# A change to a kernel

A Trainium2 kernel in raw Bass. Each change is traced through the code before it is run; then its result is given, and at the end why.

## The inputs

From the reference program:

~~~python
kernel_name = 'mk_seq_preln_d1_jaxref_r8_246a9d'
~~~

The reference program's inputs, by name, type and shape:

~~~text
L0_attn_x: float32 [4, 256, 256]
L0_attn_w_attn: float32 [256, 768]
L0_attn_b_attn: float32 [768]
L0_attn_w_proj: float32 [256, 256]
L0_attn_b_proj: float32 [256]
L0_ffn_router_w: float32 [64, 256]
L0_ffn_w1: float32 [64, 96, 256]
L0_ffn_v1: float32 [64, 96, 256]
L0_ffn_w2: float32 [64, 96, 256]
~~~

## The kernel

This version passes the check below. Parts that the changes do not touch are left out, as marked.

~~~python
from contextlib import ExitStack
import concourse.bass as bass
from concourse import mybir
F32 = mybir.dt.float32
BF16 = mybir.dt.bfloat16
F16 = mybir.dt.float16
U32 = mybir.dt.uint32
ALU = mybir.AluOpType
ACT = mybir.ActivationFunctionType
AX = mybir.AxisListType
P = 128
B, T, C = 4, 256, 256
H, D = 16, 16
E, TOPK, F, CAP = 64, 8, 96, 32
KC = C // P
HT = T // P
NT = B * HT
HG = 8
NU = B * H // HG
PARTS = [(0, 0), (0, 1), (1, 0), (1, 1), (0, 2), (2, 0)]
KP = D * len(PARTS)
EPS = 1e-5
SCALE = D ** -0.5
MASKED = -1e30
EG = P // CAP
NG = E // EG
ROW = C + E
NTOK = B * T
W2S = 9
PIECES = 6
STP = 3
WARM_UP = 13
LAST_STEP = 2 * (B - 1) + 8
N_PACK = 1 + len(PARTS) + sum(pq > pk for pq, pk in PARTS)
ATTN_CONSTS = 6
MOE_CONSTS = 5
SPREAD = [2, 3, 0]
def misc_schedule():
    use = {}
    for s in range(LAST_STEP + 1):
        for b in range(B):
            if s == 2 * b + 7:
                use["logits", b] = len(use)
        if 1 <= s <= NU:
            use["negmax", s - 1] = len(use)
        for b in range(B):
            if s == 2 * b + 5:
                use["proj", b] = len(use)
        for b in range(B):
            if s == 2 * b + 6:
                use["xt", b] = len(use)
    return use
def build(nc, x, wqk, bqk, wv, bv, wproj, bproj, rwt, w13, w2, out):
    with ExitStack() as ctx:
        ent = ctx.enter_context
        def sb(name, shape, dt):
            return ent(nc.sbuf_tensor(name, shape, dt))
        def sem(name):
            return ent(nc.semaphore(name))
        x_sb = sb("x_sb", [P, NT, C], F32)
        rows = sb("rows", [P, NT, ROW], F32)
        id32 = sb("id32", [P, P], F32)
        id16 = sb("id16", [P, P], BF16)
        causal = sb("causal", [P, P], BF16)
        before = sb("before", [P, 7, P], BF16)
        ones = sb("ones", [P, 4 * P], BF16)
        spread = sb("spread", [E, NG, P], BF16)
        tokid = sb("tokid", [P, NTOK], F16)
        w_proj = sb("w_proj", [P, KC, C], F32)
        w_rt = sb("w_rt", [P, KC, E], F32)
        b_v = sb("b_v", [P, C], F32)
        b_proj = sb("b_proj", [P, C], F32)
        b_qk = sb("b_qk", [P, 4], F32)
        stats = sb("stats", [P, B, HT, 6], F32)
        mv = sb("mv", [P, B, HT, 2], F32)
        ve = sb("ve", [P, B, HT], F32)
        rstd = sb("rstd", [P, B, HT], F32)
        mhalf = sb("mhalf", [P, HT], F32)
        sel = sb("sel", [P, NT, E], BF16)
        slot_c = sb("slot_c", [P, 2], F32)
# ... lines 81 to 85 left out
        m8 = sb("m8", [P, NT, 8], F32)
        negm = sb("negm", [P, HT], F32)
        wsum = sb("wsum", [P, HT], F32)
        wrec = sb("wrec", [P, HT], F32)
        lg = sb("lg", [P, HT, E], F32)
        lr = sb("lr", [P, HT, E], F32)
        ee = sb("ee", [P, HT, E], F32)
        nm = sb("nm", [P, 2, HT, HG], F32)
        nmp = sb("nmp", [P, 2, HT, 2, HG], BF16)
# ... lines 95 to 103 left out
        def place(name, shape, dt, offset=None):
            n = size[dt]
            for d in shape[1:]:
                n *= d
            n = (n + 31) // 32 * 32
            if offset is None:
                offset = at[0]
                at[0] += n
                assert at[0] <= top, (name, at[0], top)
            return nc.alloc_sbuf_tensor_at(name, shape, dt, offset=offset)
# ... lines 114 to 126 left out
        pt_at = at[0]
        pt = place("pt", [P, 2 * STP, 1024], F32)
        xn = nc.alloc_sbuf_tensor_at("xn", [P, B, HT, C], F32, offset=pt_at)
        a_at = at[0]
# ... lines 131 to 161 left out
        xrow = nc.dram_tensor("xrow", [NTOK, ROW], F32, kind="Internal").ap()
        ps = [ent(nc.psum_tensor(f"pair{n}", [P, 1024], F32)) for n in range(4)]
        def bank(n):
            return ps[n // 2][:, (n % 2) * 512:(n % 2) * 512 + 512]
# ... lines 166 to 172 left out
        qk_ps, v_ps = sem("qk_ps"), sem("v_ps")
        h_ready, r_ready, m_ready, l_ready, v_ready = (sem("h_ready"), sem("r_ready"), sem("m_ready"),
                                                       sem("l_ready"), sem("v_ready"))
        packed = [sem(f"packed{b}") for b in range(B)]
        xb_ready = sem("xb_ready")
        s_ps, max_done = sem("s_ps"), sem("max_done")
# ... lines 179 to 183 left out
        var2_ready, rstd2_ready, xn2_ready = sem("var2_ready"), sem("rstd2_ready"), sem("xn2_ready")
        negm_ready, e_ready, sel_ready, rows_ready = (sem("negm_ready"), sem("e_ready"), sem("sel_ready"),
                                                      sem("rows_ready"))
        rows_out = [sem(f"rows_out{b}") for b in range(B)]
# ... lines 188 to 200 left out
        MISC = misc_schedule()
        misc = bank(7)
        N_SMALL = 4 * 16
# ... lines 204 to 207 left out
        def _(sp):
            def load_w13(g):
                sp.dma_start(w13_sb[g][:, :, :, :], w13[g]).then_inc(w13_in[g], 16)
            def load_w2(g):
                sp.dma_start(w2_sb[g % W2S][:, :, :], w2[g]).then_inc(w2_in[g], 16)
            def load_x(b):
                sp.dma_start(x_sb[:, b::B, :], x[b].rearrange("(h p) c -> p h c", p=P)).then_inc(x_in[b], 16)
# ... lines 215 to 220 left out
            sp.dma_start(b_proj[:, :], bproj.partition_broadcast(P)).then_inc(small_in, 16)
            load_x(2)
            load_x(3)
            sp.dma_start(w_proj[:, :, :], wproj.rearrange("(k p) n -> p k n", p=P)).then_inc(small_in, 16)
            sp.dma_start(w_rt[:, :, :], rwt.rearrange("(k p) n -> p k n", p=P)).then_inc(small_in, 16)
            sp.wait_ge(ones_ready, 1)
            for b in range(B):
                sp.dma_start(pack[b][KP:KP + 2, :, 1, :, :].rearrange("r h g t -> r h (g t)"),
                             ones[0:2 * HG, :]).then_inc(packed[b], 16)
            for b in range(B):
                pair = spl[:, b % 2, :, :]
                for n, (pq, pk) in enumerate(PARTS):
                    if n == 0:
                        sp.wait_ge(h_ready, 4 * (b + 1))
                    if n == 1:
                        sp.wait_ge(m_ready, b + 1)
                    if n == 4:
                        sp.wait_ge(l_ready, b + 1)
                    dst = pack[b][n * D:(n + 1) * D, :, :, :, :]
                    iq, ik = 2 * pq, 2 * pk + 1
                    if ik > iq:
                        sp.dma_start(dst.rearrange("d h a g t -> d h (a g t)"),
                                     pair[:, iq:ik + 1:ik - iq, :]).then_inc(packed[b], 16)
                    else:
                        sp.dma_start(dst[:, :, 0, :, :].rearrange("d h g t -> d h (g t)"),
                                     pair[:, iq, :]).then_inc(packed[b], 16)
                        sp.dma_start(dst[:, :, 1, :, :].rearrange("d h g t -> d h (g t)"),
                                     pair[:, ik, :]).then_inc(packed[b], 16)
                if b < 3:
                    load_w13(b)
            for b in range(B):
                sp.wait_ge(packed[b], 16 * N_PACK)
            sp.wait_ge(l_ready, B)
            sp.wait_ge(v_ready, 4 * B)
            late = list(range(3, 8))
            for s in range(1, LAST_STEP + 2):
                if s <= NU:
                    u = s - 1
                    sp.wait_ge(misc_free, MISC["negmax", u] + 1)
                    sp.dma_start(pack[u // 2][KP:KP + 2, :, 0, u % 2, :], nmt[:, u % 2, :])\
                      .then_inc(negrow_in[u % 2], 16)
                if late:
                    load_w13(late.pop(0))
                    if not late:
                        load_w2(0)
                for b in range(B):
                    if s == 2 * b + 4:
                        sp.wait_ge(st_ps, STP * (2 * b + 2))
                        load_w13(8 + 2 * b)
                        load_w13(9 + 2 * b)
                        load_w2(1 + b)
                    if s == 2 * b + 9:
                        sp.wait_ge(rows_ready, b + 1)
                        sp.dma_start(xrow.rearrange("(h s b) c -> b s h c", b=B, h=HT)[b],
                                     rows[:, b::B, :]).then_inc(rows_out[b], 16)
                if s == LAST_STEP:
                    sp.wait_ge(pv_ps, NU)
                    for n in range(5, W2S):
                        load_w2(n)
            for g in range(W2S, NG):
                sp.wait_ge(down_ps, g - W2S + 1)
                load_w2(g)
            for n in range(B):
                sp.wait_ge(fin_ready, n + 1)
                for t in range(2 * n, 2 * n + 2):
                    b, half = t % B, t // B
                    sp.dma_start(out[b, half * P:(half + 1) * P, :], x_sb[:, t, :]).then_inc(out_done, 16)
            sp.wait_ge(out_done, 16 * NT)
        @block.gpsimd
        def _(pool):
            steps = [0]
            def link(ins):
                steps[0] += 1
                ins.then_inc(pool_step, 1)
                pool.wait_ge(pool_step, steps[0])
            link(pool.memset(id32[:, :], 0.0))
            pool.affine_select(out=id32[:, :], in_=id32[:, :], compare_op=ALU.not_equal, fill=1.0, base=0,
                               pattern=[[-1, P]], channel_multiplier=1).then_inc(id_ready, 1)
            link(pool.memset(mhalf[:, :], -0.5))
            def pow_rstd(b, ready, done):
                pool.wait_ge(ready, b + 1)
                pool.tensor_tensor(out=rstd[:, b, :], in0=ve[:, b, :], in1=mhalf[:, :],
                                   op=ALU.pow).then_inc(done, 1)
# ... lines 304 to 307 left out
            for b in range(B):
                pool.wait_ge(m_ready, b + 1)
                if b >= 2:
                    pool.wait_ge(packed[b - 2], 16 * N_PACK)
                pool.tensor_tensor(out=spl[:, b % 2, 4:6, :].rearrange("p a n -> p (a n)"),
                                   in0=res[:, b % 2, :, :].rearrange("p m t -> p (m t)"),
                                   in1=spl[:, b % 2, 2:4, :].rearrange("p a n -> p (a n)"),
                                   op=ALU.subtract).then_inc(l_ready, 1)
                if b == 0:
                    pow_rstd(B - 1, var_ready, rstd_ready)
# ... lines 318 to 338 left out
            pool.affine_select(out=before[:, 3:7, :], in_=before[:, 3:7, :], compare_op=ALU.is_ge, fill=0.0, base=0,
                               pattern=[[0, 4], [1, P]], channel_multiplier=-1).then_inc(moe_const, 1)
            def causal_zero(n):
                pool.wait_ge(exp_done, n + 1)
                buf, j = n % (2 * STP), n % STP
                v = pt[:, buf, :].rearrange("p (h t) -> p h t", t=T if j < 2 else P)[:, :, 0:P]
                pool.affine_select(out=v, in_=v, compare_op=ALU.is_ge, fill=0.0, base=0,
                                   pattern=[[0, 4 if j < 2 else 8], [1, P]], channel_multiplier=-1)\
                    .then_inc(causal_done, 1)
            def moe_consts(part):
                if part == 0:
                    link(pool.memset(spread[:, :, :], 0.0))
                    pool.affine_select(out=spread[:, :, :].rearrange("e g (q c) -> e g q c", q=EG),
                                       in_=spread[:, :, :].rearrange("e g (q c) -> e g q c", q=EG),
                                       compare_op=ALU.not_equal, fill=1.0, base=0,
                                       pattern=[[-EG, NG], [-1, EG], [0, CAP]], channel_multiplier=1)\
                        .then_inc(moe_const, 1)
                elif part == 1:
                    pool.iota(tokid[:, :].rearrange("p (h b s) -> p h b s", h=HT, b=B),
                              pattern=[[P * B, HT], [1, B], [B, P]], base=0, channel_multiplier=0,
                              allow_small_or_imprecise_dtypes=True).then_inc(moe_const, 1)
                elif part == 2:
                    link(pool.memset(eq4[:, :], 1.0))
                    link(pool.affine_select(out=eq4[:, :], in_=eq4[:, :], compare_op=ALU.is_ge, fill=0.0, base=0,
                                            pattern=[[-CAP, EG]], channel_multiplier=1))
                    link(pool.affine_select(out=eq4[:, :], in_=eq4[:, :], compare_op=ALU.is_ge, fill=0.0,
                                            base=CAP - 1, pattern=[[CAP, EG]], channel_multiplier=-1))
                    link(pool.iota(pc[:, :], pattern=[[-CAP, EG]], base=0, channel_multiplier=1,
                                   allow_small_or_imprecise_dtypes=True))
                    pool.tensor_tensor(out=pc[:, :], in0=pc[:, :], in1=eq4[:, :], op=ALU.mult)\
                        .then_inc(moe_const, 1)
            for s in range(LAST_STEP + 1):
                if 2 <= s < NU + 2:
                    for j in range(STP):
                        causal_zero(STP * (s - 2) + j)
                if s < 3:
                    moe_consts(s)
                for b in range(B):
                    if s == 2 * b + 5:
                        pow_rstd(b, var2_ready, rstd2_ready)
            def gather(g):
                if g % 4 == 0:
                    pool.wait_ge(tok_ready, g // 4 + 1)
                if g == 0:
                    for b in range(B):
                        pool.wait_ge(rows_out[b], 16)
                if g >= 4:
                    pool.wait_ge(xg_ps, g - 3)
                    pool.wait_ge(gate_ready, g - 3)
                pool.indirect_dma_start(out=grow[:, g % 4, :], out_offset=None, in_=xrow,
                                        in_offset=bass.IndirectOffsetOnAxis(ap=tok_i[:, g:g + 1], axis=0))\
                    .then_inc(row_in[g % 4], 16)
            for g in range(NG):
                gather(g)
        @block.scalar
        def _(act):
            def copy_xt(b):
                act.wait_ge(xt_ps, b + 1)
                if b >= 2:
                    act.wait_ge(v_ps, b - 1)
                act.activation(xnt[:, b % 2, :, :].rearrange("p k t -> p (k t)"), bank(b % 2),
                               ACT.Copy).then_inc(xt_ready, 1)
            copy_xt(0)
            act.wait_ge(scaled, 2)
            for b in range(B):
                act.wait_ge(qk_ps, b + 1)
                if b >= 2:
                    act.wait_ge(packed[b - 2], 16 * N_PACK)
                for m in range(4):
                    act.activation(spl[:, b % 2, m // 2, (m % 2) * T:(m % 2 + 1) * T],
                                   ps[1 + b % 2][:, m * T:(m + 1) * T], ACT.Identity,
                                   bias=b_qk[:, m:m + 1]).then_inc(h_ready, 1)
                if b + 1 < B:
                    copy_xt(b + 1)
                act.wait_ge(r_ready, 4 * (b + 1))
                act.activation(spl[:, b % 2, 2:4, :].rearrange("p a n -> p (a n)"),
                               res[:, b % 2, :, :].rearrange("p m t -> p (m t)"), ACT.Copy).then_inc(m_ready, 1)
            def exp_piece(n):
                act.wait_ge(st_ps, n + 1)
                if n >= 2 * STP:
                    act.wait_ge(pv_ps, n // STP - 1)
                act.activation(pt[:, n % (2 * STP), :], ps[1 + n % 2][:, :], ACT.Exp).then_inc(exp_done, 1)
            for s in range(LAST_STEP + 1):
                for b in range(B):
                    if s == 2 * b + 8:
                        act.wait_ge(negm_ready, b + 1)
                        for t in range(HT):
                            act.activation(ee[:, t, :], lg[:, t, :], ACT.Exp,
                                           bias=negm[:, t:t + 1]).then_inc(e_ready, 1)
                for b in range(B):
                    if s == 2 * b + 7:
                        act.wait_ge(misc_ps, MISC["logits", b] + 1)
                        if b:
                            act.wait_ge(sel_ready, b)
                            act.wait_ge(e_ready, HT * b)
                        act.activation(lg[:, :, :].rearrange("p t e -> p (t e)"), misc[:, 0:HT * E],
                                       ACT.Copy).then_inc(misc_free, 1)
                if 2 <= s < NU + 2:
                    exp_piece(STP * (s - 2))
                if 1 <= s <= NU:
                    u = s - 1
                    act.wait_ge(misc_ps, MISC["negmax", u] + 1)
                    if u >= 2:
                        act.wait_ge(negrow_in[u % 2], 16 * (u // 2))
                    act.activation(nmt[:, u % 2, :], misc[0:2 * HG, 0:P].bitcast(BF16), ACT.Copy)\
                        .then_inc(misc_free, 1)
                if 2 <= s < NU + 2:
                    exp_piece(STP * (s - 2) + 1)
                    exp_piece(STP * (s - 2) + 2)
                for b in range(B):
                    if s == 2 * b + 6:
                        act.wait_ge(misc_ps, MISC["xt", b] + 1)
                        act.activation(xt2[:, :, :].rearrange("p k t -> p (k t)"), misc[:, :],
                                       ACT.Copy).then_inc(misc_free, 1)
            act.wait_ge(slotc_ready, 1)
            for g in range(1, NG, 2):
                act.wait_ge(spread_ps, g + 1)
                if g > 1:
                    act.wait_ge(count_act, g // 2)
                act.activation(junk[:, 1, :], ps[SPREAD[g % 3]][:, :], ACT.Sign, bias=slot_c[:, 1:2], scale=-1.0,
                               accum_out=tok_n[:, g:g + 1]).then_inc(count_act, 1)
            for g in range(NG):
                act.wait_ge(up_ps, g + 1)
                if g:
                    act.wait_ge(hh_ready, g)
                act.activation(sil[:, :], bank(5)[:, 0:F], ACT.Silu).then_inc(sil_ready, 1)
                act.wait_ge(ht_ps, g + 1)
                if g >= 2:
                    act.wait_ge(down_ps, g - 1)
                act.activation(ht[:, g % 2, :], bank(6)[0:F, 0:P], ACT.Copy).then_inc(ht_ready, 1)
                act.wait_ge(down_ps, g + 1)
                act.wait_ge(gate_ready, g + 1)
                if g >= 2:
                    act.wait_ge(comb_ps, g - 1)
                act.activation(y3[:, g % 2, 0, :], bank(7)[:, 0:C], ACT.Copy,
                               scale=gate[:, g:g + 1]).then_inc(yh_ready, 1)
        @block.tensor
        def _(pe):
            def transpose_x(b):
                pe.wait_ge(xn_ready, HT * (b + 1))
                if b == 0:
                    pe.wait_ge(id_ready, 1)
                if b >= 2:
                    pe.wait_ge(xt_ready, b - 1)
                for t in range(HT):
                    for k in range(KC):
                        mm = pe.transpose(bank(b % 2)[:, k * T + t * P:k * T + (t + 1) * P],
                                          xn[:, b, t, k * P:(k + 1) * P], id32[:, :])
                mm.then_inc(xt_ps, 1)
            def qk(b):
                pe.wait_ge(xt_ready, b + 1)
                if b == 0:
                    pe.wait_ge(scaled, 2)
                if b >= 2:
                    pe.wait_ge(r_ready, 4 * (b - 1))
                for m in range(4):
                    for k in range(KC):
                        mm = pe.matmul(ps[1 + b % 2][:, m * T:(m + 1) * T], w_qk[:, k, m * P:(m + 1) * P],
                                       xnt[:, b % 2, k, :], start=(k == 0), stop=(k == KC - 1))
                mm.then_inc(qk_ps, 1)
            def v(b):
                if b == 0:
                    pe.wait_ge(wv_in, 16)
                if b >= 2:
                    pe.wait_ge(v_ready, 4 * (b - 1))
                for t in range(HT):
                    for k in range(KC):
                        mm = pe.matmul(bank(6 + b % 2)[:, t * C:(t + 1) * C], xnt[:, b % 2, k, t * P:(t + 1) * P],
                                       w_v[:, k, :], start=(k == 0), stop=(k == KC - 1))
                mm.then_inc(v_ps, 1)
            pe.wait_ge(ones_ready, 1)
            for n in range(WARM_UP):
                pe.matmul(bank(7), ones[:, 0:P], ones[:, :], start=True, stop=True)
            transpose_x(0)
            for b in range(B):
# ... lines 514 to 516 left out
                v(b)
            def scores(u, p):
                b, g, n = u // 2, u % 2, PIECES * u + p
                if n == 0:
                    pe.wait_ge(attn_const, ATTN_CONSTS)
                    pe.wait_ge(xt_ready, B)
                if p == 0 and g == 0:
                    pe.wait_ge(packed[b], 16 * N_PACK)
                if n >= 2:
                    pe.wait_ge(max_done, n - 1)
                nh, w, qt = (4, P, 0) if p < 2 else (2, T, 1)
                h0 = 4 * p if p < 2 else 2 * (p - 2)
                o = bank(p % 2).rearrange("q (h k) -> q h k", k=w)
                pe.matmul(o[:, :, w - P:w], id16[:, :], causal[:, :].unsqueeze(1).to_broadcast([P, nh, P]),
                          start=True, stop=False, skip_group_check=True)
                for h in range(nh):
                    mm = pe.matmul(o[:, h, :], q_of(b, g, h0 + h, qt * P, (qt + 1) * P, KP),
                                   k_of(b, g, h0 + h, 0, w, KP), start=False, stop=(h == nh - 1),
                                   skip_group_check=True)
                mm.then_inc(s_ps, 1)
            def negmax(u):
                pe.wait_ge(nmp_ready, u + 1)
                misc_wait("negmax", u)
                o = misc[0:2 * HG, 0:P].bitcast(BF16)
                for t in range(HT):
                    mm = pe.transpose(o[:, t * P:(t + 1) * P],
                                      nmp[:, u % 2, t, :, :].rearrange("p a h -> p (a h)"), id16[:, :])
                mm.then_inc(misc_ps, 1)
            def misc_wait(kind, n):
                if MISC[kind, n]:
                    pe.wait_ge(misc_free, MISC[kind, n])
                else:
                    pe.wait_ge(v_ready, 4 * B)
            def scores_t(u, j):
                b, g, n = u // 2, u % 2, STP * u + j
                if j == 0:
                    pe.wait_ge(negrow_in[u % 2], 16 * (u // 2 + 1))
                if n == 0:
                    pe.wait_ge(r_ready, 4 * B)
                    pe.wait_ge(h_ready, 4 * B)
                if n >= 2:
                    pe.wait_ge(exp_done, n - 1)
                o = ps[1 + n % 2]
                if j < 2:
                    for h in range(4):
                        mm = pe.matmul(o[:, h * T:(h + 1) * T], k_of(b, g, 4 * j + h, 0, P, KP + 2),
                                       q_of(b, g, 4 * j + h, 0, T, KP + 2), start=True, stop=True)
                else:
                    for h in range(HG):
                        mm = pe.matmul(o[:, h * P:(h + 1) * P], k_of(b, g, h, P, T, KP + 2),
                                       q_of(b, g, h, P, T, KP + 2), start=True, stop=True)
                mm.then_inc(st_ps, 1)
            def pv(u, sums):
                b, g = u // 2, u % 2
                if not sums:
                    pe.wait_ge(causal_done, STP * (u + 1))
                    if u == 0:
                        pe.wait_ge(v_ready, 4 * B)
                    else:
                        pe.wait_ge(yt_ready, u)
                c0 = T if sums else 0
                for par in range(2):
                    for kt in range(HT):
                        for q in range(4):
                            h = 2 * q + par
                            w = oz[:, par, :] if sums else vz[:, kt * B + b, HG * g + h, :]
                            buf = STP * u + (h // 4 if kt == 0 else 2)
                            n = T if kt == 0 else P
                            hh0 = (h % 4 if kt == 0 else h) * n
                            mm = pe.matmul(bank(6)[32 * q:32 * q + 32, c0 + kt * P:c0 + T], w,
                                           pt[:, buf % (2 * STP), hh0:hh0 + n],
                                           start=(par == 0 and kt == 0 and not sums), stop=(par == 1 and kt == 1),
                                           skip_group_check=True)
                if sums:
                    mm.then_inc(pv_ps, 1)
            def project(b):
                pe.wait_ge(yt_ready, 2 * b + 2)
                misc_wait("proj", b)
                for t in range(HT):
                    for k in range(KC):
                        mm = pe.matmul(misc[:, t * C:(t + 1) * C], y_t[:, b % 2, k, t * P:(t + 1) * P],
                                       w_proj[:, k, :], start=(k == 0), stop=(k == KC - 1))
                mm.then_inc(misc_ps, 1)
            def transpose_xn2(b):
                pe.wait_ge(xn2_ready, HT * (b + 1))
                misc_wait("xt", b)
                for t in range(HT):
                    for k in range(KC):
                        mm = pe.transpose(misc[:, k * T + t * P:k * T + (t + 1) * P],
                                          rows[:, t * B + b, k * P:(k + 1) * P], id32[:, :])
                mm.then_inc(misc_ps, 1)
            def logits(b):
                misc_wait("logits", b)
                for t in range(HT):
                    for k in range(KC):
                        mm = pe.matmul(misc[:, t * E:(t + 1) * E], xt2[:, k, t * P:(t + 1) * P], w_rt[:, k, :],
                                       start=(k == 0), stop=(k == KC - 1))
                mm.then_inc(misc_ps, 1)
            for s in range(LAST_STEP + 1):
                live = s < NU
                if live:
                    scores(s, 0)
                    scores(s, 1)
                for b in range(B):
                    if s == 2 * b + 7:
                        logits(b)
                if 2 <= s < NU + 2:
                    scores_t(s - 2, 0)
                if 1 <= s <= NU:
                    negmax(s - 1)
                if live:
                    scores(s, 2)
                if 3 <= s < NU + 3:
                    pv(s - 3, False)
                if live:
                    scores(s, 3)
                for b in range(B):
                    if s == 2 * b + 5:
                        project(b)
                if 2 <= s < NU + 2:
                    scores_t(s - 2, 1)
                if live:
                    scores(s, 4)
                if 3 <= s < NU + 3:
                    pv(s - 3, True)
                if live:
                    scores(s, 5)
                for b in range(B):
                    if s == 2 * b + 6:
                        transpose_xn2(b)
                if 2 <= s < NU + 2:
                    scores_t(s - 2, 2)
            pe.wait_ge(sel_ready, B)
            pe.wait_ge(moe_const, MOE_CONSTS)
            pe.wait_ge(exp_done, STP * NU)
            for half in range(HT):
                srcs = [(t, ones[:, :]) for t in range(B * half)]
                srcs += [(half * B + b, before[:, 3 - b:7 - b, :].rearrange("p a t -> p (a t)")) for b in range(B)]
                for n, (t, r) in enumerate(srcs):
                    mm = pe.matmul(bank(2 + half)[0:E, :], sel[:, t, :], r, start=(n == 0), stop=(n == len(srcs) - 1))
                mm.then_inc(cum_ps, 1)
            pe.wait_ge(cumc_ready, HT)
            pe.wait_ge(misc_free, len(MISC))
            for g in range(NG):
                if g >= 3:
                    if (g - 3) % 2 == 0:
                        pe.wait_ge(count_dve, (g - 3) // 2 + 1)
                    else:
                        pe.wait_ge(count_act, (g - 3) // 2 + 1)
                for half in range(HT):
                    mm = pe.matmul(ps[SPREAD[g % 3]][:, half * 512:(half + 1) * 512], spread[:, g, :],
                                   cumc[:, half * 512:(half + 1) * 512], start=True, stop=True)
                mm.then_inc(spread_ps, 1)
            pe.wait_ge(count_dve, NG // 2)
            pe.wait_ge(count_act, NG // 2)
            def transpose_rows(g):
                pe.wait_ge(row_in[g % 4], 16 * (g // 4 + 1))
                if g:
                    pe.wait_ge(xg_ready, g)
                for k in range(KC):
                    mm = pe.transpose(bank(4)[:, k * P:(k + 1) * P], grow[:, g % 4, k * P:(k + 1) * P], id32[:, :])
                mm.then_inc(xg_ps, 1)
            def combine(g, n):
# ... lines 680 to 686 left out
                for t in range(NT):
                    mm = pe.matmul(bank(t // 2)[:, (t % 2) * C:(t % 2 + 1) * C], onehot[:, g % 2, t * P:(t + 1) * P],
                                   y3[:, g % 2, n, :], start=(g == 0 and n == 0 and t % 2 == 0),
                                   stop=(g == NG - 1 and n == 2), skip_group_check=True)
                    if n == 2 and (t == NT - 1 or (g == NG - 1 and t % 2)):
                        mm.then_inc(comb_ps, 1)
            transpose_rows(0)
            for g in range(NG + 1):
# ... lines 695 to 716 left out
                if g < NG:
# ... lines 718 to 721 left out
                    for q in range(EG):
                        mm = pe.matmul(bank(7)[q * CAP:(q + 1) * CAP, 0:C], ht[:, g % 2, q * CAP:(q + 1) * CAP],
                                       w2_sb[g % W2S][:, q, :], start=True, stop=True)
                    mm.then_inc(down_ps, 1)
                if g:
                    combine(g - 1, 2)
        @block.vector
        def _(dve):
            steps = [0]
            def link(ins):
                steps[0] += 1
                ins.then_inc(dve_step, 1)
                dve.wait_ge(dve_step, steps[0])
            def moments(b):
                for t in range(HT):
                    ins = dve.bn_stats(stats[:, b, t, :], x_sb[:, t * B + b, :])
                    if t == HT - 1:
                        link(ins)
                for t in range(HT):
                    ins = dve.bn_aggr(mv[:, b, t, :], stats[:, b, t, :])
                    if t == HT - 1:
                        link(ins)
                return dve.tensor_scalar(ve[:, b, :], mv[:, b, :, 1], EPS, None, ALU.add)
            def moments1(b):
                dve.wait_ge(x_in[b], 16)
                moments(b).then_inc(var_ready, 1)
            def norm1(b):
                dve.wait_ge(rstd_ready, b + 1)
                for t in range(HT):
                    dve.tensor_scalar(xn[:, b, t, :], x_sb[:, t * B + b, :], mv[:, b, t, 0:1],
                                      rstd[:, b, t:t + 1], ALU.subtract, ALU.mult).then_inc(xn_ready, 1)
# ... lines 753 to 763 left out
            for b in range(B):
                if b >= 2:
                    dve.wait_ge(l_ready, b - 1)
                for m in range(4):
                    dve.wait_ge(h_ready, 4 * b + 2 * (m // 2) + 2)
# ... lines 769 to 776 left out
                for t in range(HT):
                    for par in range(2):
                        pv_in = bank(6 + b % 2)[:, t * C:(t + 1) * C].rearrange("p (h a d) -> p h a d", a=2, d=D)
                        bias = b_v[:, :].rearrange("p (h a d) -> p h a d", a=2, d=D)
                        dve.tensor_tensor(vz[:, t * B + b, par::2, par * D:(par + 1) * D], pv_in[:, :, par, :],
                                          bias[:, :, par, :], ALU.add).then_inc(v_ready, 1)
                if b == 0:
                    moments1(3)
                    norm1(3)
            def row_max(u, p):
                n = PIECES * u + p
                dve.wait_ge(s_ps, n + 1)
                w, qt = (P, 0) if p < 2 else (T, 1)
                h0, nh = (4 * p, 4) if p < 2 else (2 * (p - 2), 2)
                dve.tensor_reduce(nm[:, u % 2, qt, h0:h0 + nh], bank(p % 2).rearrange("q (h k) -> q h k", k=w),
                                  AX.X, ALU.max, negate=True).then_inc(max_done, 1)
            def negmax_parts(u):
                dve.wait_ge(max_done, PIECES * (u + 1))
                if u >= 2:
                    dve.wait_ge(misc_ps, MISC["negmax", u - 2] + 1)
                link(dve.tensor_copy(nmp[:, u % 2, :, 0, :], nm[:, u % 2, :, :]))
                dve.tensor_tensor(nmp[:, u % 2, :, 1, :], nm[:, u % 2, :, :], nmp[:, u % 2, :, 0, :],
                                  ALU.subtract).then_inc(nmp_ready, 1)
            def normalise(u):
                b, g = u // 2, u % 2
                dve.wait_ge(pv_ps, u + 1)
                if b >= 2 and g == 0:
                    dve.wait_ge(misc_ps, MISC["proj", b - 2] + 1)
                link(dve.reciprocal(rden[:, :], bank(6)[:, T:2 * T]))
                dve.tensor_tensor(y_t[:, b % 2, g, :], bank(6)[:, 0:T], rden[:, :], ALU.mult).then_inc(yt_ready, 1)
            def residual_norm2(b):
                dve.wait_ge(misc_ps, MISC["proj", b] + 1)
                dve.wait_ge(xb_ready, HT * (b + 1))
                dve.tensor_tensor(x_sb[:, b::B, :], misc.rearrange("p (t c) -> p t c", t=HT), x_sb[:, b::B, :],
                                  ALU.add).then_inc(misc_free, 1)
                dve.wait_ge(misc_free, MISC["proj", b] + 1)
                moments(b).then_inc(var2_ready, 1)
                dve.wait_ge(rstd2_ready, b + 1)
                for t in range(HT):
                    dve.tensor_scalar(rows[:, t * B + b, 0:C], x_sb[:, t * B + b, :], mv[:, b, t, 0:1],
                                      rstd[:, b, t:t + 1], ALU.subtract, ALU.mult).then_inc(xn2_ready, 1)
            def choose(b):
                dve.wait_ge(misc_free, MISC["logits", b] + 1)
                for t in range(HT):
                    link(dve.max(m8[:, t, :], lg[:, t, :]))
                    link(dve.match_replace(lr[:, t, :], m8[:, t, :], lg[:, t, :], -3.0e38))
                if b:
                    dve.wait_ge(e_ready, HT * b)
                dve.tensor_scalar(negm[:, :], m8[:, 0:HT, 0], -1.0, None, ALU.mult).then_inc(negm_ready, 1)
                dve.tensor_tensor(sel[:, b::B, :], lr[:, :, :], lg[:, :, :], ALU.not_equal).then_inc(sel_ready, 1)
            def expert_weights(b):
                dve.wait_ge(e_ready, HT * (b + 1))
                dve.wait_ge(sel_ready, b + 1)
                link(dve.tensor_tensor(lr[:, :, :], ee[:, :, :], sel[:, b::B, :], ALU.mult))
                link(dve.tensor_reduce(wsum[:, :], lr[:, :, :], AX.X, ALU.add))
                link(dve.reciprocal(wrec[:, :], wsum[:, :]))
                for t in range(HT):
                    ins = dve.tensor_scalar(rows[:, t * B + b, C:ROW], lr[:, t, :], wrec[:, t:t + 1], None, ALU.mult)
                    if t == HT - 1:
                        ins.then_inc(rows_ready, 1)
                    else:
                        link(ins)
            for s in range(LAST_STEP + 1):
                if s < NU:
                    for p in range(PIECES):
                        row_max(s, p)
                    negmax_parts(s)
                if 3 <= s < NU + 3:
                    normalise(s - 3)
                for b in range(B):
                    if s == 2 * b + 8:
                        expert_weights(b)
                for b in range(B):
                    if s == 2 * b + 5:
                        residual_norm2(b)
                    if s == 2 * b + 7:
                        choose(b)
            dve.wait_ge(moe_const, MOE_CONSTS)
            link(dve.tensor_reduce(slot_c[:, 0:1], pc[:, :], AX.X, ALU.add))
            dve.tensor_scalar(slot_c[:, 1:2], slot_c[:, 0:1], 0.5, None, ALU.add).then_inc(slotc_ready, 1)
            dve.wait_ge(pv_ps, NU)
            for half in range(HT):
                dve.wait_ge(cum_ps, half + 1)
                dve.tensor_scalar(cumc[:, half * 512:(half + 1) * 512], bank(2 + half)[0:E, :], 2.0 * CAP, None,
                                  ALU.min).then_inc(cumc_ready, 1)
            for g in range(0, NG, 2):
                dve.wait_ge(spread_ps, g + 1)
                if g:
                    dve.wait_ge(count_dve, g // 2)
                dve.tensor_scalar(junk[:, 0, :], ps[SPREAD[g % 3]][:, :], slot_c[:, 0:1], 0.0, ALU.is_le, ALU.add,
                                  accum_out=tok_n[:, g:g + 1]).then_inc(count_dve, 1)
                if g % 4 == 2:
                    dve.wait_ge(count_act, g // 2 + 1)
                    dve.wait_ge(count_dve, g // 2 + 1)
                    odd = tok_n[:, g - 1:g + 2:2]
                    link(dve.tensor_scalar(odd, odd, 0.5, NTOK / 2, ALU.mult, ALU.add))
                    dve.tensor_scalar(tok_i[:, g - 2:g + 2], tok_n[:, g - 2:g + 2], NTOK - 1.0, None, ALU.min)\
                        .then_inc(tok_ready, 1)
            def take_rows(g):
                dve.wait_ge(row_in[g % 4], 16 * (g // 4 + 1))
                link(dve.tensor_tensor(g4[:, :], grow[:, g % 4, C + EG * g:C + EG * (g + 1)], eq4[:, :], ALU.mult))
                dve.tensor_reduce(gate[:, g:g + 1], g4[:, :], AX.X, ALU.add).then_inc(gate_ready, 1)
                dve.wait_ge(xg_ps, g + 1)
                if g >= 2:
                    dve.wait_ge(up_ps, g - 1)
                dve.tensor_copy(xgt[:, g % 2, :, :].rearrange("p k t -> p (k t)"), bank(4)[:, 0:KC * P])\
                    .then_inc(xg_ready, 1)
# ... lines 884 to 909 left out
_INS = ["x", "wqk", "bqk", "wv", "bv", "wproj", "bproj", "rwt", "w13", "w2"]
def kernel(L0_attn_x, L0_attn_w_attn, L0_attn_b_attn, L0_attn_w_proj, L0_attn_b_proj, L0_ffn_router_w, L0_ffn_w1,
# ... lines 912 to 915 left out
    def a(v):
        return np.ascontiguousarray(v)
# ... lines 918 to 929 left out
    args = [nc.dram_tensor(f"in_{n}", host[n].shape, mybir.dt.from_np(host[n].dtype), kind="ExternalInput").ap()
            for n in _INS]
    out = nc.dram_tensor("out_0", (B, T, C), F32, kind="ExternalOutput").ap()
# ... lines 933 to 936 left out
~~~

## The check

Each version is built for the chip and then run in the instruction-level simulator with its race detector on. The run must end, and the outputs must be finite and agree with the reference within bounds. A version can fail by a data race, a semaphore race, a deadlock, NaN or inf, wrong values, a read of memory that it has not written, or a refusal by the build. The simulator fills memory that was never written with NaN and refuses most reads of bytes that still belong to an earlier tile. The race detector takes semaphore waits and drains, with what follows from them, as order. Queue order serves between TensorE's matmuls and transposes, except in the row-tile case below; on another engine it does not order a compute instruction's write after an earlier compute instruction's read, whatever the distance. It also counts as data races, when nothing orders them, two engines on one PSUM bank and 32-partition quadrant, reads included; two matmuls from different row tiles of one tiling mode into one bank and quadrant; and two Pool instructions in which different Q7 cores both read or both write the same 16 partitions, the cores being counted from each operand's start partition. A wait on an engine's compute instruction covers its earlier compute instructions. Most reads of SBUF or PSUM bytes last written under another tensor's name are refused, padding included.

## Change 1, to the kernel above

~~~diff
--- before.py
+++ after.py
@@ -29,8 +29,8 @@
 W2S = 9
 PIECES = 6
 STP = 3
-WARM_UP = 13
-LAST_STEP = 2 * (B - 1) + 8
+WARM_UP = 11
+LAST_STEP = 2 * (B - 1) + 7
 N_PACK = 1 + len(PARTS) + sum(pq > pk for pq, pk in PARTS)
 ATTN_CONSTS = 6
 MOE_CONSTS = 5
@@ -39,15 +39,14 @@
     use = {}
     for s in range(LAST_STEP + 1):
         for b in range(B):
-            if s == 2 * b + 7:
+            if s == 2 * b + 6:
                 use["logits", b] = len(use)
+            if s == 2 * b + 5:
+                use["proj", b] = len(use)
         if 1 <= s <= NU:
             use["negmax", s - 1] = len(use)
         for b in range(B):
             if s == 2 * b + 5:
-                use["proj", b] = len(use)
-        for b in range(B):
-            if s == 2 * b + 6:
                 use["xt", b] = len(use)
     return use
 def build(nc, x, wqk, bqk, wv, bv, wproj, bproj, rwt, w13, w2, out):
@@ -248,10 +247,6 @@
                                      pair[:, ik, :]).then_inc(packed[b], 16)
                 if b < 3:
                     load_w13(b)
-            for b in range(B):
-                sp.wait_ge(packed[b], 16 * N_PACK)
-            sp.wait_ge(l_ready, B)
-            sp.wait_ge(v_ready, 4 * B)
             late = list(range(3, 8))
             for s in range(1, LAST_STEP + 2):
                 if s <= NU:
@@ -259,6 +254,11 @@
                     sp.wait_ge(misc_free, MISC["negmax", u] + 1)
                     sp.dma_start(pack[u // 2][KP:KP + 2, :, 0, u % 2, :], nmt[:, u % 2, :])\
                       .then_inc(negrow_in[u % 2], 16)
+                if s == 1:
+                    for b in range(B):
+                        sp.wait_ge(packed[b], 16 * N_PACK)
+                    sp.wait_ge(l_ready, B)
+                    sp.wait_ge(v_ready, 4 * B)
                 if late:
                     load_w13(late.pop(0))
                     if not late:
@@ -269,7 +269,7 @@
                         load_w13(8 + 2 * b)
                         load_w13(9 + 2 * b)
                         load_w2(1 + b)
-                    if s == 2 * b + 9:
+                    if s == 2 * b + 8:
                         sp.wait_ge(rows_ready, b + 1)
                         sp.dma_start(xrow.rearrange("(h s b) c -> b s h c", b=B, h=HT)[b],
                                      rows[:, b::B, :]).then_inc(rows_out[b], 16)
@@ -420,13 +420,7 @@
                 act.activation(pt[:, n % (2 * STP), :], ps[1 + n % 2][:, :], ACT.Exp).then_inc(exp_done, 1)
             for s in range(LAST_STEP + 1):
                 for b in range(B):
-                    if s == 2 * b + 8:
-                        act.wait_ge(negm_ready, b + 1)
-                        for t in range(HT):
-                            act.activation(ee[:, t, :], lg[:, t, :], ACT.Exp,
-                                           bias=negm[:, t:t + 1]).then_inc(e_ready, 1)
-                for b in range(B):
-                    if s == 2 * b + 7:
+                    if s == 2 * b + 6:
                         act.wait_ge(misc_ps, MISC["logits", b] + 1)
                         if b:
                             act.wait_ge(sel_ready, b)
@@ -442,11 +436,17 @@
                         act.wait_ge(negrow_in[u % 2], 16 * (u // 2))
                     act.activation(nmt[:, u % 2, :], misc[0:2 * HG, 0:P].bitcast(BF16), ACT.Copy)\
                         .then_inc(misc_free, 1)
+                for b in range(B):
+                    if s == 2 * b + 6:
+                        act.wait_ge(negm_ready, b + 1)
+                        for t in range(HT):
+                            act.activation(ee[:, t, :], lg[:, t, :], ACT.Exp,
+                                           bias=negm[:, t:t + 1]).then_inc(e_ready, 1)
                 if 2 <= s < NU + 2:
                     exp_piece(STP * (s - 2) + 1)
                     exp_piece(STP * (s - 2) + 2)
                 for b in range(B):
-                    if s == 2 * b + 6:
+                    if s == 2 * b + 5:
                         act.wait_ge(misc_ps, MISC["xt", b] + 1)
                         act.activation(xt2[:, :, :].rearrange("p k t -> p (k t)"), misc[:, :],
                                        ACT.Copy).then_inc(misc_free, 1)
@@ -618,10 +618,13 @@
                     scores(s, 0)
                     scores(s, 1)
                 for b in range(B):
-                    if s == 2 * b + 7:
+                    if s == 2 * b + 6:
                         logits(b)
                 if 2 <= s < NU + 2:
                     scores_t(s - 2, 0)
+                for b in range(B):
+                    if s == 2 * b + 5:
+                        project(b)
                 if 1 <= s <= NU:
                     negmax(s - 1)
                 if live:
@@ -630,22 +633,19 @@
                     pv(s - 3, False)
                 if live:
                     scores(s, 3)
-                for b in range(B):
-                    if s == 2 * b + 5:
-                        project(b)
+                if 3 <= s < NU + 3:
+                    pv(s - 3, True)
+                if live:
+                    scores(s, 4)
                 if 2 <= s < NU + 2:
                     scores_t(s - 2, 1)
                 if live:
-                    scores(s, 4)
-                if 3 <= s < NU + 3:
-                    pv(s - 3, True)
-                if live:
                     scores(s, 5)
-                for b in range(B):
-                    if s == 2 * b + 6:
-                        transpose_xn2(b)
                 if 2 <= s < NU + 2:
                     scores_t(s - 2, 2)
+                for b in range(B):
+                    if s == 2 * b + 5:
+                        transpose_xn2(b)
             pe.wait_ge(sel_ready, B)
             pe.wait_ge(moe_const, MOE_CONSTS)
             pe.wait_ge(exp_done, STP * NU)
@@ -804,13 +804,14 @@
                     dve.wait_ge(misc_ps, MISC["proj", b - 2] + 1)
                 link(dve.reciprocal(rden[:, :], bank(6)[:, T:2 * T]))
                 dve.tensor_tensor(y_t[:, b % 2, g, :], bank(6)[:, 0:T], rden[:, :], ALU.mult).then_inc(yt_ready, 1)
-            def residual_norm2(b):
+            def residual(b):
                 dve.wait_ge(misc_ps, MISC["proj", b] + 1)
                 dve.wait_ge(xb_ready, HT * (b + 1))
                 dve.tensor_tensor(x_sb[:, b::B, :], misc.rearrange("p (t c) -> p t c", t=HT), x_sb[:, b::B, :],
                                   ALU.add).then_inc(misc_free, 1)
                 dve.wait_ge(misc_free, MISC["proj", b] + 1)
                 moments(b).then_inc(var2_ready, 1)
+            def norm2(b):
                 dve.wait_ge(rstd2_ready, b + 1)
                 for t in range(HT):
                     dve.tensor_scalar(rows[:, t * B + b, 0:C], x_sb[:, t * B + b, :], mv[:, b, t, 0:1],
@@ -837,20 +838,30 @@
                     else:
                         link(ins)
             for s in range(LAST_STEP + 1):
-                if s < NU:
-                    for p in range(PIECES):
-                        row_max(s, p)
-                    negmax_parts(s)
+                live = s < NU
+                if live:
+                    row_max(s, 0)
+                    row_max(s, 1)
+                for b in range(B):
+                    if s == 2 * b + 5:
+                        residual(b)
+                if live:
+                    row_max(s, 2)
+                for b in range(B):
+                    if s == 2 * b + 5:
+                        norm2(b)
+                    if s == 2 * b + 6:
+                        choose(b)
+                    if s == 2 * b + 7:
+                        expert_weights(b)
+                if live:
+                    row_max(s, 3)
                 if 3 <= s < NU + 3:
                     normalise(s - 3)
-                for b in range(B):
-                    if s == 2 * b + 8:
-                        expert_weights(b)
-                for b in range(B):
-                    if s == 2 * b + 5:
-                        residual_norm2(b)
-                    if s == 2 * b + 7:
-                        choose(b)
+                if live:
+                    row_max(s, 4)
+                    row_max(s, 5)
+                    negmax_parts(s)
             dve.wait_ge(moe_const, MOE_CONSTS)
             link(dve.tensor_reduce(slot_c[:, 0:1], pc[:, :], AX.X, ALU.add))
             dve.tensor_scalar(slot_c[:, 1:2], slot_c[:, 0:1], 0.5, None, ALU.add).then_inc(slotc_ready, 1)
~~~

### Trace

1. Diff hunks in order.
 - `WARM_UP` goes 13 to 11. `LAST_STEP` becomes 2*3+7 = 13.
 - `misc_schedule`: logits at 2b+6, proj before negmax at 2b+5, xt at 2b+5. This sets bank 7 turns on `misc_ps`/`misc_free`.
 - SP: the waits on `packed`, `l_ready`, `v_ready` move behind the first `nmt` to `pack` DMA. The `xrow` store moves to s == 2b+8.
 - ACT: the logits copy moves to 2b+6, the `ee` exponentials to 2b+6 after the negmax copy, the `xt2` copy to 2b+5.
 - PE: logits at 2b+6, project before negmax, `pv(.., True)` before `scores(s, 4)`, `scores_t(.., 1)` before `scores(s, 5)`, `transpose_xn2` last at 2b+5.
 - DVE: `residual_norm2` splits into `residual` and `norm2`, both placed between row_max pieces. choose is at 2b+6, expert_weights at 2b+7, and normalise before row_max 4.
 - The Pool block has no hunk.

2. Warm-up. `for n in range(WARM_UP)` writes bank 7 with start and stop set, and nothing reads it. The number changes only time.

3. Bank 7 numbering. NU = 4*16/8 = 8.
 - The dictionary gives negmax 0..3 = 0..3, then proj0 = 4, negmax4 = 5, xt0 = 6, logits0 = 7, negmax5 = 8, proj1 = 9, negmax6 = 10, xt1 = 11, logits1 = 12, negmax7 = 13.
 - After those come proj2 = 14, xt2 = 15, logits2 = 16, proj3 = 17, xt3 = 18, logits3 = 19.
 - PE issues logits, project, negmax, transpose_xn2 within a step, the same order. Each use k waits `misc_free` >= k and each consumer waits `misc_ps` >= k+1, so the ACT and DVE increments of `misc_free` alternate through PE. No ambiguous count arises here.

4. Does the early SP DMA touch something unordered? At s = 1 it waits `misc_free` >= 1.
 - That follows the ACT copy of negmax 0, which follows PE's negmax(0), which follows PE's `pe.wait_ge(packed[b], 16 * N_PACK)` for b = 0 and its `v_ready` 4*B wait.
 - It writes `pack[0]` rows KP..KP+1, side 0, half 0. The ones DMAs write side 1. The row pair is read by scores_t(0), which waits `negrow_in`.
 - The removed waits return in `if s == 1`, before the next `load_w13`. The ordering survives through PE.

5. DVE normalise moved before row_max 4, first at s = 3. `normalise(0)` waits `pv_ps` >= 1.
 - PE gives it in `pv(0, True)`, placed after `scores(3, 3)`. That is n = 21 and waits `max_done` >= 20, which is row_max(3, 1).
 - DVE has done row_max 0..3 by then or can do them, since `scores(3, 3)` precedes the pv. `causal_done` 3 comes from Pool's step 2. No cycle at s = 3, and s = 4 has the same shape.

6. Step s = 5, b = 0, the first with `residual` and `norm2`.
 - PE: `scores(5,0)`, `scores(5,1)` (n = 30, 31) wait `max_done` 29 and 30. The latter is row_max(4,5), done in DVE's step 4.
 - `scores_t(3,0)` is n = 9 and waits `exp_done` 8, from ACT's step 4.
 - `project(0)` waits `yt_ready` 2 (normalise(1), DVE's step 4) and `misc_free` 4.
 - DVE: row_max(5,0), row_max(5,1), then `residual(0)` waits `misc_ps` 5, adds, and `moments(0)` raises `var2_ready` to 1. Then row_max(5,2), made possible by `scores(5,2)`, which waits `max_done` 31. Then `norm2(0)` starts with `dve.wait_ge(rstd2_ready, b + 1)`, that is 1.

7. Who raises `rstd2_ready`, and can it do so at that point? Pool does, in its step loop:
 `for j in range(STP): causal_zero(STP * (s - 2) + j)` stands before `if s == 2 * b + 5: pow_rstd(b, var2_ready, rstd2_ready)`.
 At s = 5 the loop runs causal_zero(9), (10), (11). The last one executes `pool.wait_ge(exp_done, n + 1)`, which is 12. The semaphore wait on Pool's stream keeps `pow_rstd` behind it.

8. Who raises `exp_done` to 12? ACT's `exp_piece(STP * (s - 2) + 2)` at s = 5 is exp_piece(11), which waits `st_ps` >= 12. Earlier steps give pieces up to 8, so 9 to 11 all belong to step 5. `st_ps` 12 comes from PE's `scores_t(3, 2)`, n = 3*3+2 = 11.

9. Where does PE issue it? The new order is `scores(s, 4)`, `scores_t(s - 2, 1)`, `scores(s, 5)`, `scores_t(s - 2, 2)`.
 - `scores(5, 4)` is n = 34 and waits `max_done` 33, met by row_max(5,2).
 - `scores(5, 5)` is n = 35 and executes `pe.wait_ge(max_done, n - 1)`, that is 34.
 - `max_done` is incremented once per row_max. Five full steps give 30, and row_max(5,0), (5,1), (5,2) give 33. The 34th is row_max(5, 3).

10. DVE issues `row_max(s, 3)` only after the block holding `norm2(b)`. The cycle is therefore:
 - DVE `norm2(0)` waits for Pool `pow_rstd(0)`;
 - Pool waits in causal_zero(11) for `exp_done` 12;
 - ACT exp_piece(11) waits for `st_ps` 12;
 - PE waits in scores(5,5) for `max_done` 34;
 - that increment sits behind DVE `norm2(0)`.
 
 Before the change all six row_max calls preceded `residual_norm2`, so `scores(5, 5)` could run, and the chain was open.

11. Could something else break the cycle? In the printed code `max_done` is raised only in row_max, `st_ps` only in scores_t, `exp_done` only in exp_piece, and `rstd2_ready` only by `pow_rstd` at 2b+5. Left-out Pool lines 304 to 307 and 318 to 338 stand before the step loop. A second norm needs `var2_ready`, which depends on project(0), so a copy of it there is not supported by the printed lines. ACT before exp_piece(11) has the negmax(4) copy, which needs `misc_free` 5 from `residual`, already given. The stall is on no timing choice.

12. Remaining places, briefly.
 - `choose` at 2b+6 waits the logits copy, and the `ee` exponentials wait `negm_ready` from it. ACT's exp_piece 0 and the negmax copy precede them and need no later DVE work.
 - `expert_weights(b)` at 2b+7 waits `e_ready`, raised in ACT step 2b+6.
 - `xrow` waits `rows_ready` at 2b+8.
 - None of these is reached, since the cycle closes at s = 5.

13. Weighing. Steps 0 to 4 show no new unordered access in the printed lines; the early `pack` DMA is the most exposed, and PE's earlier waits order it. The five-member chain at s = 5 is certain on every schedule. The forecast is a deadlock, met with DVE in `norm2(0)` and PE in `scores(5, 5)`.

Verdict before the run: it deadlocks (chance of passing: 2 in 100).

### Result

The version deadlocked.

~~~text
DeadlockException: Deadlock detected!
simulate(): machine quiescent with 46 timeline(s) still parked — deadlock:
  core 0 I-1266: parked on SemWait { wait: SyncWait { sync_type: semaphore, id: 133, ant_name: Some("max_done"), wait_mode: sem_ge_imm, wait_value: Some(34), wait_reg: None }, receive_overhead_ns: 29 }
  core 0 I-190: parked on SemWait { wait: SyncWait { sync_type: semaphore, id: 143, ant_name: Some("misc_free"), wait_mode: sem_ge_imm, wait_value: Some(9), wait_reg: None }, receive_overhead_ns: 0 }
  core 0 I-2786: parked on SemWait { wait: SyncWait { sync_type: semaphore, id: 145, ant_name: Some("rstd2_ready"), wait_mode: sem_ge_imm, wait_value: Some(1), wait_reg: None }, receive_overhead_ns: 7 }
[cut]
~~~

## Trying a fix

Step 10 of the trace names this cycle. I-1266 is PE's wait in scores(5, 5) for max_done 34; I-2786 is DVE's in norm2(0) for rstd2_ready 1. I-190, misc_free 9, is SP awaiting negmax 5. Pool's norm must precede its causal pieces; the other odd steps share the slip.

~~~diff
--- before.py
+++ after.py
@@ -369,4 +369,7 @@
                         .then_inc(moe_const, 1)
             for s in range(LAST_STEP + 1):
+                for b in range(B):
+                    if s == 2 * b + 5:
+                        pow_rstd(b, var2_ready, rstd2_ready)
                 if 2 <= s < NU + 2:
                     for j in range(STP):
@@ -374,7 +377,4 @@
                 if s < 3:
                     moe_consts(s)
-                for b in range(B):
-                    if s == 2 * b + 5:
-                        pow_rstd(b, var2_ready, rstd2_ready)
             def gather(g):
                 if g % 4 == 0:
~~~

Pool now needs only var2_ready from residual(b), which follows project(b) and row_max(s, 1). At s = 5 nothing before it needs causal_zero(9): pv(2, False) waits for causal_done 9, given in step 4. Steps 7 and 9 have the same shape. The move changes no count or space. A second fault after step 5 remains the main risk, though the choose and ee orders close no printed cycle. Chance of passing: 87 in 100.

The patched version passed the check.

The run confirms that the cycle is gone and no second fault shows; the patched version was not run on a chip. The patch cures it. It orders somewhat more than the cycle asks: at s = 5, 7 and 9 all three causal pieces wait behind `pow_rstd`. "must precede its causal pieces" is too strong: only the third piece has to follow. "the other odd steps share the slip" holds for s = 7 alone; at s = 9 no `scores` or `row_max` is live, and s = 11 has no causal piece.

## Why change 1 failed

An in-order stream holds back an increment as long as anything ahead of it waits. In the step loop Pool raises `rstd2_ready` after `causal_zero(STP * (s - 2) + 2)`, whose `exp_done` count needs `scores(s, 5)` on PE. That makes every `row_max` up to `row_max(s, 3)` a condition of the norm. In the first kernel Pool had the same order, but DVE ran all six `row_max` calls before `residual_norm2`. The code alone makes the cycle, so a chip would hang too (not run).

The trace in hindsight. The forecast was right. Step 7 found Pool's order, and steps 9 and 10 decided the case by the count of `max_done`; both hold. Step 11 touched left-out Pool lines but rested on the printed dependence on `var2_ready`. The result settles that no unseen line raises `rstd2_ready` in time. Step 4's ordering of the early `pack` DMA stands in the patched version too, which passed.

To carry over. When a wait is moved earlier between pieces of work on one engine, follow its producer's whole in-order stream, including unchanged blocks on other engines, and check that nothing ahead of the increment needs work now placed after the wait.
